# A change to a kernel

A Trainium2 kernel in raw Bass. Each change is traced through the code before it is run; then its result is given, and at the end why.

## The inputs

From the reference program:

~~~python
kernel_name = 'mk_xattn_ffn_d2_seqx_r8_0e7dd9'
~~~

The reference program's inputs, by name, type and shape:

~~~text
x: float32 [4, 256, 256]
ctx_1024: float32 [4, 256, 128]
L0_xattn_in_proj_w: float32 [256, 128]
L0_xattn_conv_w: float32 [256, 1, 4]
L0_xattn_conv_b: float32 [256]
L0_xattn_x_proj_w: float32 [40, 256]
L0_xattn_dt_proj_w: float32 [256, 8]
L0_xattn_dt_proj_b: float32 [256]
L0_xattn_A_log: float32 [256, 16]
L0_xattn_D: float32 [256]
L0_ffn_W_up: float32 [16, 448, 256]
L0_ffn_W_gate: float32 [16, 448, 256]
L0_ffn_W_down: float32 [16, 256, 448]
L0_ffn_gate_inp: float32 [16, 256]
L1_xattn_in_proj_w: float32 [256, 128]
L1_xattn_conv_w: float32 [256, 4]
L1_xattn_conv_b: float32 [256]
L1_xattn_x_proj_w: float32 [40, 256]
L1_xattn_dt_proj_w: float32 [256, 8]
L1_xattn_dt_proj_b: float32 [256]
L1_xattn_A_log: float32 [256, 16]
L1_xattn_D: float32 [256]
L1_ffn_w_gate: float32 [256, 64]
L1_ffn_w_shared_up: float32 [256, 128]
L1_ffn_w_shared_down: float32 [64, 256]
L1_ffn_w_up: float32 [64, 256, 64]
L1_ffn_w_down: float32 [64, 32, 256]
~~~

## The kernel

This version passes the check below. Parts that the changes do not touch are left out, as marked.

~~~python
from contextlib import ExitStack
import concourse.bass as bass
from concourse import mybir
ALU = mybir.AluOpType
ACT = mybir.ActivationFunctionType
F32 = mybir.dt.float32
F32R = mybir.dt.float32r
BF16 = mybir.dt.bfloat16
AX_X = mybir.AxisListType.X
P = 128
BANK = 512
class Stage:
    def __init__(self, sem):
        self.sem, self.n = sem, 0
    def mark(self, ins, by=1):
        ins.then_inc(self.sem, by)
        self.n += by
        return self.n
def build(nc, x, ctxT, in_projT, ssm_par, x_projT, dt_projT, gate0T, up0T, down0T,
# ... lines 20 to 22 left out
    TOK = B * L
    TT = TOK // P
    C = x.shape[1]
    KC = C // P
    DI = in_projT.shape[2]
    ND = DI // P
    NS = 16
    DR = dt_projT.shape[1]
    HALF = TOK // 2
# ... lines 32 to 35 left out
    TOPK0 = 4
# ... lines 37 to 41 left out
    RING = 2
    STEPS = 2 * NS
    NB = (TOPK0 * TOK + E0 * (P - 1)) // P
# ... lines 45 to 48 left out
    with ExitStack() as ctx:
# ... lines 50 to 53 left out
        ps = ctx.enter_context(nc.psum_tensor("ps", [P, 8, BANK], F32))
        ident = sb("ident", [P, P])
        sel3 = sb("sel3", [P, 2 * NS], BF16)
        tri = sb("tri", [P, 2, P], BF16)
        sel64 = sb("sel64", [P, NG * P], BF16)
        xs = sb("xs", [P, TT, C])
# ... lines 60 to 63 left out
        alog = sb("alog", [P, NL, ND, NS])
# ... lines 65 to 72 left out
        negA = sb("negA", [P, NL, ND, NS])
# ... lines 74 to 77 left out
        dA = sb("dA", [P, RING, ND, HALF])
        dBu = sb("dBu", [P, RING, ND, HALF])
        hs = sb("hs", [P, RING, ND, HALF])
        hC = sb("hC", [P, RING, ND, HALF])
        xn_rows = hs[:, :, :, :].rearrange("p r d t -> p (r d t)").rearrange("p (j c) -> p j c", c=C)
        Csb = sb("Csb", [P, RING, HALF])
        Bsb = sb("Bsb", [P, RING, HALF])
        stats = sb("stats", [P, TT, 6])
        mv = sb("mv", [P, TT, 2])
        rstd = sb("rstd", [P, TT])
# ... lines 88 to 106 left out
        slot_f = sb("slot_f", [P, TOPK0, TT])
        slot_u = sb("slot_u", [P, TOPK0, TT], mybir.dt.uint32)
        wk = sb("wk", [P, TOPK0, TT])
# ... lines 110 to 120 left out
        zero = ysb[:, 0, :]
# ... lines 122 to 126 left out
        bcd = nc.dram_tensor("bcd", (2, STEPS + RING, HALF), F32, kind="Internal").ap()
        GR = 4
        GN = grp1.shape[2]
        with (nc.sbuf_tensor("ug0", [P, WR, KC, 2 * H0], F32) as ug0, nc.sbuf_tensor("dn0", [HP, WR, HK, C], F32) as dn0,
              nc.sbuf_tensor("u", [P, ND, TOK], F32) as u, nc.sbuf_tensor("du", [P, ND, TOK], F32) as du,
              nc.sbuf_tensor("y1", [P, ND, TOK], F32) as y1):
            xb = y1[:, 0, :]
            z0 = y1
# ... lines 135 to 144 left out
        s_gk = [sem(f"s_gk{k}") for k in range(TOPK0 - 1)]
        s_gj = [sem(f"s_gj{j}") for j in range(TT)]
        s_scat = [sem(f"s_scat{k}") for k in range(TOPK0)]
        s_zero, ranks_in, rows_stored = sem("s_zero"), sem("ranks_in"), sem("rows_stored")
        s_g1 = [sem(f"s_g1{i}") for i in range(GR)]
        s_store = sem("s_store")
        pe_s, act_s, dve_s, pool_s = Stage(sem("pe_s")), Stage(sem("act_s")), Stage(sem("dve_s")), Stage(sem("pool_s"))
        b_ready, c_ready = sem("b_ready"), sem("c_ready")
        da_ready, csb_ready = sem("da_ready"), sem("csb_ready")
        dbu_done, scan_done = sem("dbu_done"), sem("scan_done")
        hc_done, y_done = sem("hc_done"), sem("y_done")
        s_bcd = sem("s_bcd")
        s_b, s_c = ([sem(f"s_{n}{q}") for q in range(RING)] for n in "bc")
        w_loaded = sem("w_loaded")
        x_turned, xdT_ready = sem("x_turned"), sem("xdT_ready")
        up_done, th_done, p_done, h_done = sem("up_done"), sem("th_done"), sem("p_done"), sem("h_done")
        h_turned, hT_ready, dn_done, y_evac = sem("h_turned"), sem("hT_ready"), sem("dn_done"), sem("y_evac")
        da1, dbu1, scan1, hc1, add1 = (sem(n) for n in ("da1", "dbu1", "scan1", "hc1", "add1"))
        s_comb = sem("s_comb")
        g_g, g_v, g_w, g_th, g_p, g_q, g_h, g_dn, g_hhi, g_hlo, g_whi, g_wlo = (sem(f"g_{n}") for n in
            ("g", "v", "w", "th", "p", "q", "h", "dn", "hhi", "hlo", "whi", "wlo"))
        block = ctx.enter_context(nc.Block())
        x_t = x.rearrange("(j p) c -> p j c", p=P)
# ... lines 168 to 185 stand in the diff
            return i * BODY + c
        def per(i, c, ring):
            return i * (BODY // ring) + c // ring
        BODIES = 2 * NS // BSTEP
        SLOTS = (NB - LEAD + BODY - 1) // BODY * BODY + LEAD
        def bodies(eng, body):
            for h in range(2):
                first = h * BODIES // 2
                with eng.Fori(first, first + BODIES // 2) as i:
                    body(i, h, (i - first) * BSTEP)
            with eng.Fori(BODIES, (SLOTS - LEAD) // BODY) as i:
                body(i, None, None)
        @block.sync
        def _(sp):
            sp.dma_start(ctx_sb[:, 0:HALF], ctxT[:, 0:HALF]).then_inc(s_in[0], 16)
            sp.dma_start(inp[:, :, :], in_projT.rearrange("k p d -> p k d")).then_inc(s_in[0], 16)
            sp.dma_start(par[:, :, :, :], ssm_par[:, :, :, 0:8]).then_inc(s_par, 16)
            sp.dma_start(ctx_sb[:, HALF:TOK], ctxT[:, HALF:TOK]).then_inc(s_ctx, 16)
            sp.dma_start(xs[:, :, :], x_t).then_inc(s_in[3], 16)
            sp.dma_start(alog[:, :, :, :], ssm_par[:, :, :, 8:8 + NS]).then_inc(s_in[1], 16)
            sp.dma_start(xpr[:, :, :, :], x_projT).then_inc(s_in[1], 16)
            sp.dma_start(dtp_w[:, :, :], dt_projT.rearrange("k r d -> r k d")).then_inc(s_in[1], 16)
            sp.dma_start(ident[:, :], ident_in).then_inc(s_in[2], 16)
# ... lines 209 to 216 left out
            sp.wait_ge(dve_s.sem, DVE["zero"])
            sp.dma_start(xd.rearrange("(b p) c -> p b c", p=P), zero[:, :].unsqueeze(1).to_broadcast([P, NB + 1 + RING, C])).then_inc(s_zero, 16)
# ... lines 219 to 223 left out
            sp.dma_start(yd.rearrange("(b p) c -> p b c", p=P), zero[:, :].unsqueeze(1).to_broadcast([P, NB, C])).then_inc(s_zero, 16)
# ... lines 225 to 228 left out
            for k in range(TOPK0):
# ... lines 230 to 249 left out
            for h in range(2):
                tiles = slice(h * TT // 2, (h + 1) * TT // 2)
                sp.wait_ge(dve_s.sem, DVE[f"out{h}"])
                sp.dma_start(out_t[:, tiles, :], xs[:, tiles, :]).then_inc(s_store, 16)
            sp.wait_ge(s_store, 32)
        @block.tensor
        def _(pe):
            def mark(ins, name):
                assert PE[name] == pe_s.n + 1, name
                pe_s.mark(ins)
            def project_in(k, h):
                for d in range(ND):
                    ins = pe.matmul(ps[:, 2 * d + h, :], inp[:, k, d * P:(d + 1) * P],
                                    ctx_sb[:, h * HALF:(h + 1) * HALF], start=True, stop=True)
                return ins
            def prep0():
                pe.wait_ge(s_in[0], 32)
                mark(project_in(0, 0), "xin0_0")
                pe.wait_ge(s_ctx, 16)
                mark(project_in(0, 1), "xin0_1")
                pe.wait_ge(s_in[1], 48)
                for h in range(2):
                    pe.wait_ge(dve_s.sem, DVE[f"u0_{h}"])
                    for d in range(ND):
                        ins = pe.matmul(ps[:, 4 + h, :], xpr[:, 0, d, :], u[:, d, h * HALF:(h + 1) * HALF],
                                        start=(d == 0), stop=(d == ND - 1))
                    mark(ins, f"xdbl0_{h}")
                for h in range(2):
                    pe.wait_ge(act_s.sem, AC[f"bc0_{h}"])
                    for d in range(ND):
                        ins = pe.matmul(ps[:, 2 * d + h, :], dtp_w[:, 0, d * P:(d + 1) * P],
                                        dtlo[:, h * HALF:(h + 1) * HALF], start=True, stop=True)
                    mark(ins, f"dtp0_{h}")
            def xdbl1(h):
                pe.wait_ge(act_s.sem, AC["xdbl1_0"] if h else AC["th_u1_1"])
                pe.wait_ge(dve_s.sem, DVE["u1"])
                for d in range(ND):
                    ins = pe.matmul(ps[:, 7, :], xpr[:, 1, d, :], u[:, d, h * HALF:(h + 1) * HALF],
                                    start=(d == 0), stop=(d == ND - 1))
                mark(ins, f"xdbl1_{h}")
            def dtp1(d, h):
                before = ("xdbl1_1", "v1_0_0", "v1_0_1", "v1_1_0")[2 * d + h]
                pe.wait_ge(act_s.sem, AC[before])
                mark(pe.matmul(ps[:, 7, :], dtp_w[:, 1, d * P:(d + 1) * P], xb[0:DR, h * HALF:(h + 1) * HALF],
                               start=True, stop=True), f"dtp1_{d}_{h}")
            def rep(h, n, q, S):
                rhs = bc3[:, h * HALF:(h + 1) * HALF]
# ... lines 297 to 300 left out
                pe.matmul(ps[:, 6 + q, :], sel3[:, bass.ds(n + NS, 1)].to_broadcast([P, P]), rhs,
                          start=True, stop=True).then_inc(c_ready, 1)
            def ysum(h, q, S):
                pe.wait_ge(hc_done, S + RING + 1)
                for d in range(ND):
                    ins = pe.matmul(ps[:, 2 * h + d, :], ident[:, :], hC[:, q, d, :],
                                    start=False, stop=True, skip_group_check=True)
                ins.then_inc(y_done, 1)
            def mixer0():
                pe.wait_ge(dve_s.sem, DVE["bc0_1"])
                for q in range(RING):
                    rep(0, q, q, q)
                pe.wait_ge(dve_s.sem, DVE["consts"])
                pe.wait_ge(dve_s.sem, DVE["max0_1"])
                for h in range(2):
                    for d in range(ND):
                        ins = pe.matmul(ps[:, 2 * h + d, :], diagD[:, d, :],
                                        u[:, d, h * HALF:(h + 1) * HALF], start=True, stop=True)
                    mark(ins, f"y_init{h}")
                for h in range(2):
                    base = h * NS
                    with pe.Fori(1, NS // RING) as j:
                        for q in range(RING):
                            rep(h, j * RING + q, q, base + j * RING + q)
                            ysum(h, q, base + j * RING + q - RING)
# ... lines 326 to 342 stand in the diff
                        for c in range(KC):
                            ins = pe.transpose(ps[:, 2 * h + c, (j % 4) * P:(j % 4 + 1) * P],
                                               xn_rows[:, j, c * P:(c + 1) * P],
                                               ident[:, :])
                    mark(ins, f"xnT{k}_{h}")
            def logits(k, gate, E):
                pe.wait_ge(s_in[4], 6 * 16)
                for h in range(2):
                    pe.wait_ge(act_s.sem, AC[f"xnT{k}_{h}"])
                    for j in range(TT // 2):
                        t = (h * TT // 2 + j) * P
                        for c in range(KC):
                            ins = pe.matmul(ps[:, 4 + h, j * E:(j + 1) * E], xnT[:, c, t:t + P], gate[:, c, :],
                                            start=(c == 0), stop=(c == KC - 1))
                    mark(ins, f"logit{k}_{h}")
            def table(t, i, c, high):
                return pe.value_load(t[0:1, bass.ds(nth(i, c), 1)], min_val=0, max_val=high)
            ug_flat = ug0[:, :, :, :].rearrange("p w k n -> p (w k n)")
            dn_flat = dn0[:, :, :, :].rearrange("p w k n -> p (w k n)")
            def expert_of(i, c):
                if not has(i, c):
                    return None
                return table(blk_need, i, c, E0), table(blk_ring, i, c, WR - 1)
            def up(i, c, held, w):
# ... lines 367 to 376 left out
            def turn_x(i, c):
# ... lines 378 to 382 left out
                for kc in range(KC):
                    ins = pe.transpose(ps[:, 6, kc * P:(kc + 1) * P], xd_sb[:, c % RING, kc * P:(kc + 1) * P], ident[:, :])
                ins.then_inc(x_turned, 1)
            def turn_h(i, c):
# ... lines 387 to 391 left out
                for m in range(HK):
                    ins = pe.transpose(ps[0:HP, 4, m * P:(m + 1) * P], hx[:, c % 2, m * HP:(m + 1) * HP], ident[:, :])
# ... lines 394 to 413 left out
            def ffn0():
# ... lines 415 to 420 left out
                pe.wait_ge(act_s.sem, AC["xin1"])
# ... lines 422 to 435 left out
            def shared_up1():
                for h in range(2):
                    for c in range(KC):
                        ins = pe.matmul(ps[:, 6 + h, :], shu[:, c, :], xnT[:, c, h * HALF:(h + 1) * HALF],
# ... lines 440 to 455 left out
            def up1(q, h, n):
                if n is not None:
                    pe.wait_ge(g_p, n)
                for part, done in ((0, g_g), (1, g_v)):
                    if part == 1 and n is not None:
                        pe.wait_ge(g_q, n)
                    ins = parts(ps[:, 4 + part, :], w_hi, w_lo, x_hi, x_lo,
                                [((slice(None), q % RING, slice((2 * c + part) * P, (2 * c + part + 1) * P)),
                                  (slice(None), c, slice(h * HALF, (h + 1) * HALF))) for c in range(KC)], True)
# ... lines 465 to 467 left out
                pe.matmul(ps[:, 6, :], selr[:, q % RING, :], w_of[:, h * HALF:(h + 1) * HALF],
                          start=True, stop=True).then_inc(g_w, 1)
            def down1(q, h, n):
                pe.wait_ge(g_hlo, n)
                for t in range(4):
                    j = 4 * h + t
                    ins = parts(ps[:, j // 2, (j % 2) * C:(j % 2 + 1) * C], h_hi, h_lo, w_hi, w_lo,
                                [((slice(None), h, slice(t * P, (t + 1) * P)),
                                  (slice(None), q % RING, slice(4 * P, 4 * P + C)))], False)
                ins.then_inc(g_dn, 1)
            def ffn1():
                pe.wait_ge(pool_s.sem, POOL["xlo1_1"])
# ... lines 480 to 505 left out
            prep0()
            pe.sem_inc(y_done, RING)
# ... lines 508 to 512 left out
            mark(project_in(1, 1), "xin1")
# ... lines 514 to 519 left out
            pe.wait_ge(dve_s.sem, DVE["route1"])
            for h in range(2):
                for j in range(4):
                    ins = pe.transpose(ps[:, 6 + h, j * P:(j + 1) * P],
                                       w2x[:, 4 * h + j, :, :].rearrange("p a e -> p (a e)"), ident[:, :])
# ... lines 525 to 527 left out
        def _(act):
            def mark(ins, name):
                assert AC[name] == act_s.n + 1, name
                act_s.mark(ins)
            def prep0():
                halves = [slice(h * HALF, (h + 1) * HALF) for h in range(2)]
                act.wait_ge(dve_s.sem, DVE["hpar"])
                for h, t in enumerate(halves):
                    act.wait_ge(pe_s.sem, PE[f"xin0_{h}"])
                    for d in range(ND):
                        ins = act.activation(u[:, d, t], ps[:, 2 * d + h, :], ACT.Identity, scale=hpar[:, 0, d, 3:4],
                                             bias=hpar[:, 0, d, 4:5])
                    mark(ins, f"tap0_{h}")
                for h, t in enumerate(halves):
                    act.wait_ge(dve_s.sem, DVE[f"conv0_{h}"])
                    mark(act.activation(t0[:, :, t], u[:, :, t], ACT.Tanh), f"th_u0_{h}")
                for h, t in enumerate(halves):
                    act.wait_ge(pe_s.sem, PE[f"xdbl0_{h}"])
                    act.activation(dtlo[:, t], ps[0:DR, 4 + h, :], ACT.Copy)
                    mark(act.activation(bc3[:, t], ps[:, 4 + h, :], ACT.Copy), f"bc0_{h}")
                for h, t in enumerate(halves):
                    act.wait_ge(pe_s.sem, PE[f"dtp0_{h}"])
                    for d in range(ND):
                        ins = act.activation(t1[:, d, t], ps[:, 2 * d + h, :], ACT.Abs, bias=par[:, 0, d, 5:6])
                    mark(ins, f"abs0_{h}")
                    act.wait_ge(act_s.sem, AC[f"abs0_{h}"])
                    mark(act.activation(t0[:, :, t], t1[:, :, t], ACT.Exp, scale=-1.0), f"e0_{h}")
                    if h == 0:
                        act.wait_ge(dve_s.sem, DVE["zh0"])
                        mark(act.activation(gate_th[:, :, :], z0[:, :, :], ACT.Tanh), "zth0")
                for h, t in enumerate(halves):
                    act.wait_ge(act_s.sem, AC[f"e0_{h}"])
                    mark(act.activation(t1[:, :, t], t0[:, :, t], ACT.Ln, bias=1.0), f"ln0_{h}")
            def mixer0():
                for h in range(2):
                    if h == 1:
                        act.wait_ge(pool_s.sem, POOL["delta0_1"])
                    base = h * NS
                    with act.Fori(0, NS // RING) as j:
# ... lines 567 to 574 left out
            def decay(k, h, n, q):
                for d in range(ND):
                    ins = act.activation(
                        dA[:, q, d, :].rearrange("p (b l) -> p b l", b=2)[:, :, 1:L],
                        delta[:, d, h * HALF:(h + 1) * HALF].rearrange("p (b l) -> p b l", b=2)[:, :, 1:L],
                        ACT.Exp, scale=negA[:, k, d, bass.ds(n, 1)])
                return ins
            def take_xn(k):
                for h in range(2):
                    act.wait_ge(pe_s.sem, PE[f"xnT{k}_{h}"])
                    mark(act.activation(xnT[:, :, h * HALF:(h + 1) * HALF], ps[:, 2 * h:2 * h + 2, :], ACT.Copy), f"xnT{k}_{h}")
# ... lines 586 to 588 left out
            prep0()
            mark(act.activation(negA[:, 1, :, :], alog[:, 1, :, :], ACT.Exp), "negA1")
            act.wait_ge(dve_s.sem, DVE["delta0_0"])
            act.sem_inc(csb_ready, RING)
            act.wait_ge(dve_s.sem, DVE["consts"])
            act.wait_ge(pool_s.sem, POOL["zero"])
# ... lines 595 to 599 left out
            def take_xin1():
                act.wait_ge(pe_s.sem, PE["xin1"])
                mark(act.activation(t0[:, :, :].rearrange("p d (h t) -> p (d h) t", h=2), ps[:, 0:4, :], ACT.Copy), "xin1")
# ... lines 603 to 605 left out
            def take_xdbl1(h):
                act.wait_ge(pe_s.sem, PE[f"xdbl1_{h}"])
                mark(act.activation(xb[:, h * HALF:(h + 1) * HALF], ps[:, 7, :], ACT.Copy), f"xdbl1_{h}")
            def take_dtp1(d, h):
                act.wait_ge(pe_s.sem, PE[f"dtp1_{d}_{h}"])
                mark(act.activation(delta[:, d, h * HALF:(h + 1) * HALF], ps[:, 7, :], ACT.Identity,
# ... lines 612 to 620 left out
            def y_start1(d):
                act.wait_ge(s_bcd, 4 * 16)
                act.wait_ge(pe_s.sem, PE["dtp1_1_1"])
                mark(act.activation(y1[:, d, :], u[:, d, :], ACT.Copy, scale=par[:, 1, d, 6:7]), f"y1_{d}")
            def load_rows(i, c):
                if isinstance(i, int):
                    act.wait_ge(ranks_in, act.value_load(blk_rank[0:1, c:c + 1], min_val=1, max_val=TOPK0))
# ... lines 628 to 658 left out
            def load_row(row, t, q):
                dst, done = ((Bsb, s_b), (Csb, s_c))[row]
                act.dma_start(dst[:, q, :], bcd[row, bass.ds(t, 1), :].to_broadcast([P, HALF])).then_inc(done[q], 16)
# ... lines 662 to 702 left out
            act.wait_ge(ranks_in, TOPK0)
# ... lines 704 to 723 left out
            for h in range(2):
                t = slice(h * HALF, (h + 1) * HALF)
# ... lines 726 to 728 left out
            for h in range(2):
                t = slice(h * HALF, (h + 1) * HALF)
                act.wait_ge(act_s.sem, AC[f"xnT1_{h}"])
                mark(act.activation(x_hi[:, :, t], xnT[:, :, t], ACT.Copy), f"xhi1_{h}")
            for h in range(2):
                act.wait_ge(pe_s.sem, PE[f"logit1_{h}"])
                mark(act.activation(r0[:, 4 * h:4 * h + 4, :].rearrange("p j e -> p (j e)"), ps[:, 4 + h, 0:4 * E1],
                                    ACT.Exp, scale=-1.0), f"ex1_{h}")
            for h in range(2):
                act.wait_ge(pe_s.sem, PE[f"sh_up{h}"])
                mark(act.activation(th[P // 2:P, h, :], ps[P // 2:P, 6 + h, :], ACT.Tanh, scale=0.5), f"sh_th{h}")
            for h in range(2):
                act.wait_ge(pe_s.sem, PE[f"wT1_{h}"])
                mark(act.activation(w_of[:, h * HALF:(h + 1) * HALF], ps[:, 6 + h, :], ACT.Copy), f"whi1_{h}")
# ... lines 743 to 766 left out
        def _(pool):
# ... lines 768 to 772 left out
            pool.memset(first1[:, :, :], 1.0).then_inc(pool_s.sem, 1)
            pool.sem_inc(hc_done, RING)
            def rstd_of(stat, tiles=slice(0, TT)):
                pool.wait_ge(dve_s.sem, DVE[stat])
                pool.wait_ge(pool_s.sem, POOL["zero"])
                pool.tensor_tensor(rstd[:, tiles], mv[:, tiles, 1], expo[:, tiles], ALU.pow).then_inc(pool_s.sem, 1)
            def times_c(q):
                return pool.tensor_tensor(hC[:, q, :, :], hs[:, q, :, :],
                                          Csb[:, q, :].unsqueeze(1).to_broadcast([P, ND, HALF]), ALU.mult)
            rstd_of("zstat0")
            t = slice(HALF, TOK)
            pool.wait_ge(dve_s.sem, DVE["w0_1"])
            pool.wait_ge(act_s.sem, AC["ln0_1"])
            pool.tensor_tensor(t1[:, :, t], t1[:, :, t], du[:, :, t], ALU.subtract).then_inc(pool_s.sem, 1)
            pool.wait_ge(pool_s.sem, POOL["l0_1"])
            pool.tensor_tensor(delta[:, :, t], delta[:, :, t], t1[:, :, t], ALU.add).then_inc(pool_s.sem, 1)
            pool.wait_ge(pool_s.sem, POOL["delta0_1"])
            pool.tensor_tensor(du[:, :, t], delta[:, :, t], u[:, :, t], ALU.mult).then_inc(pool_s.sem, 1)
            with pool.Fori(0, STEPS // RING) as i:
                for q in range(RING):
# ... lines 793 to 795 left out
                    pool.wait_ge(y_done, S + 1)
                    times_c(q).then_inc(hc_done, 1)
            for h in range(2):
                rstd_of(f"nstat0_{h}", slice(4 * h, 4 * h + 4))
            pool.wait_ge(dve_s.sem, DVE["slots0"])
            pool.wait_ge(s_zero, 32)
            for k in range(TOPK0):
# ... lines 803 to 806 left out
            for row in range(2):
                src = xb[32 + NS * row:32 + NS * (row + 1)]
                pool.dma_start(bcd[row, 0:STEPS].rearrange("(h n) t -> n h t", h=2),
                               src.rearrange("n (h t) -> n h t", h=2)).then_inc(s_bcd, 16)
                pool.dma_start(bcd[row, STEPS:STEPS + RING], src[0:RING, 0:HALF]).then_inc(s_bcd, 16)
            pool.sem_inc(hc1, RING)
            pool.wait_ge(act_s.sem, AC["y1_1"])
            for h in range(2):
                with pool.Fori(0, NS // RING) as i:
                    for q in range(RING):
                        t = i * RING + q + h * NS
                        pool.wait_ge(scan1, t + RING + 1)
                        pool.wait_ge(s_c[q], (i + h * (NS // RING)) * 16 + 16)
                        times_c(q).then_inc(hc1, 1)
                        pool.wait_ge(hc1, t + RING + 1)
                        y = y1[:, :, h * HALF:(h + 1) * HALF]
                        pool.tensor_tensor(y, y, hC[:, q, :, :], ALU.add).then_inc(add1, 1)
                        pool.wait_ge(add1, t + 1)
            pool.sem_inc(pool_s.sem, 1)
            stored = [pool.value_load(end_g[0:1, e:e + 1], min_val=3, max_val=NB + 3) for e in range(E0 - TOPK0, E0 - 1)]
            for k in range(TOPK0):
                pool.wait_ge(y_evac, stored[k] if k < TOPK0 - 1 else NB + 3)
                pool.sem_inc(rows_stored, 1)
                pool.wait_ge(rows_stored, k + 1)
                for j in range(TT):
# ... lines 832 to 838 stand in the diff
                t = slice(h * HALF, (h + 1) * HALF)
                pool.wait_ge(act_s.sem, AC[f"xhi1_{h}"])
                pool.tensor_tensor(x_lo[:, :, t], xnT[:, :, t], x_hi[:, :, t].bitcast(F32), ALU.subtract).then_inc(pool_s.sem, 1)
            with pool.Fori(0, NG // GR) as i:
                for q in range(GR):
                    pool.wait_ge(g_whi, i * GR + q + 1)
                    pool.tensor_tensor(w_lo[:, q % RING, :], g1w[:, q, :], w_hi[:, q % RING, :].bitcast(F32), ALU.subtract).then_inc(g_wlo, 1)
        @block.vector
        def _(dve):
            dch = Stage(sem("dch"))
            def link(ins):
                dch.mark(ins)
                dve.wait_ge(dch.sem, dch.n)
            def mark(ins, name, wait=False):
                assert DVE[name] == dve_s.n + 1, name
                dve_s.mark(ins)
                if wait:
                    dve.wait_ge(dve_s.sem, dve_s.n)
            def taps(k, d, dst, src):
                for s in range(1, 4):
                    ins = dve.scalar_tensor_tensor(dst[:, :, s:L], src[:, :, 0:L - s], hpar[:, k, d, 3 - s:4 - s],
                                                   dst[:, :, s:L], ALU.mult, ALU.add)
                    if s < 3:
                        link(ins)
                return ins
            halves = [slice(h * HALF, (h + 1) * HALF) for h in range(2)]
            def prep0():
                dve.wait_ge(s_in[3], 16)
                for j in range(TT // 2):
                    dve.bn_stats(stats[:, j, :], xs[:, j, :])
                for h, t in enumerate(halves):
                    dve.wait_ge(act_s.sem, AC[f"tap0_{h}"])
                    for d in range(ND):
                        ins = taps(0, d, u[:, d, t].rearrange("p (b l) -> p b l", b=2),
                                   ps[:, 2 * d + h, :].rearrange("p (b l) -> p b l", b=2))
                    mark(ins, f"conv0_{h}")
                for h, t in enumerate(halves):
                    dve.wait_ge(act_s.sem, AC[f"th_u0_{h}"])
                    mark(dve.scalar_tensor_tensor(u[:, :, t], t0[:, :, t], 1.0, u[:, :, t], ALU.add, ALU.mult), f"u0_{h}")
                norm_stats("zstat0", range(TT), TT // 2)
                constants()
                for h, t in enumerate(halves):
                    if h == 1:
                        dve.wait_ge(pool_s.sem, POOL["zr0"])
                        link(dve.tensor_scalar(rstd[:, :], rstd[:, :], 0.5, None, ALU.mult))
                        for j in range(TT):
                            ins = half_norm(z0, j)
                        mark(ins, "zh0")
                    dve.wait_ge(act_s.sem, AC[f"bc0_{h}"])
                    link(dve.tensor_tensor(du[64:P, 0, t], ps[64:P, 4 + h, :], bc3[64:P, t], ALU.subtract))
                    link(dve.tensor_copy(bc3[64:P, t], du[64:P, 0, t]))
                    mark(dve.tensor_tensor(bc3[96:P, t], du[96:P, 0, t], bc3[96:P, t], ALU.subtract), f"bc0_{h}")
                for h, t in enumerate(halves):
                    dve.wait_ge(act_s.sem, AC[f"abs0_{h}"])
                    for d in range(ND):
                        ins = dve.tensor_scalar(delta[:, d, t], ps[:, 2 * d + h, :], par[:, 0, d, 5:6], 0.0, ALU.add, ALU.max)
                    mark(ins, f"max0_{h}")
                    dve.wait_ge(act_s.sem, AC[f"e0_{h}"])
                    link(dve.tensor_scalar(du[:, :, t], t0[:, :, t], 1.0, None, ALU.add))
                    mark(dve.scalar_tensor_tensor(du[:, :, t], du[:, :, t], 1.0, t0[:, :, t], ALU.subtract, ALU.subtract), f"w0_{h}")
                t = halves[0]
                dve.wait_ge(act_s.sem, AC["ln0_0"])
                link(dve.tensor_tensor(t1[:, :, t], t1[:, :, t], du[:, :, t], ALU.subtract))
                mark(dve.tensor_tensor(delta[:, :, t], delta[:, :, t], t1[:, :, t], ALU.add), "delta0_0", True)
                mark(dve.tensor_tensor(du[:, :, t], delta[:, :, t], u[:, :, t], ALU.mult), "du0_0", True)
                dve.wait_ge(act_s.sem, AC["zth0"])
                mark(dve.scalar_tensor_tensor(gate_th[:, :, :], gate_th[:, :, :], 1.0, z0[:, :, :], ALU.add, ALU.mult), "G0")
            def conv1(d):
                dve.wait_ge(act_s.sem, AC["xin1"])
# ... lines 908 to 928 left out
            def constants():
                dve.wait_ge(s_in[2], 32)
                for d in range(ND):
                    dve.tensor_scalar(diagD[:, d, :], ident[:, :], par[:, 0, d, 6:7], None, ALU.mult)
                dve.wait_ge(act_s.sem, AC["negA"])
                dve.wait_ge(pool_s.sem, POOL["zero"])
# ... lines 935 to 937 left out
            def drive(h, q, row):
                return dve.tensor_tensor(dBu[:, q, :, :], du[:, :, h * HALF:(h + 1) * HALF],
                                         row.unsqueeze(1).to_broadcast([P, ND, HALF]), ALU.mult)
# ... lines 941 to 944 left out
            def mixer0():
                for h in range(2):
                    if h == 1:
                        dve.wait_ge(pool_s.sem, POOL["du0_1"])
                    base = h * NS
                    with dve.Fori(0, NS // RING) as j:
                        for q in range(RING):
                            S = j * RING + q + base
                            dve.wait_ge(b_ready, S + 1)
                            drive(h, q, ps[:, 4 + q, :]).then_inc(dbu_done, 1)
                            dve.wait_ge(da_ready, S + 1)
                            dve.wait_ge(dbu_done, S + RING + 1)
                            dve.wait_ge(hc_done, S + 1)
                            scan(q).then_inc(scan_done, 1)
            def norm_stats(name, tiles, seen=0):
                for j in tiles[seen:]:
                    ins = dve.bn_stats(stats[:, j, :], xs[:, j, :])
                link(ins)
                for j in tiles:
                    ins = dve.bn_aggr(mv[:, j, :], stats[:, j, :])
                link(ins)
                v = mv[:, tiles[0]:tiles[-1] + 1, 1]
                mark(dve.tensor_scalar(v, v, EPS, None, ALU.add), name)
# ... lines 968 to 982 stand in the diff
                dve.wait_ge(pool_s.sem, POOL["y1"])
                for h in range(2):
                    t = slice(h * HALF, (h + 1) * HALF)
                    link(dve.tensor_tensor(y1[:, :, t], y1[:, :, t], t0[:, :, t], ALU.mult))
                    dve.wait_ge(act_s.sem, AC[f"zth1_{h}"])
                    mark(dve.scalar_tensor_tensor(t0[:, :, t], t1[:, :, t], 1.0, y1[:, :, t], ALU.add, ALU.mult), f"yz1_{h}")
            def norm_out(k):
# ... lines 990 to 995 stand in the diff
                for h in range(2):
                    dve.wait_ge(pool_s.sem, POOL[f"nr{k}_{h}"])
                    for j in range(4 * h, 4 * h + 4):
                        ins = dve.tensor_scalar(xn_rows[:, j, :], xs[:, j, :], mv[:, j, 0:1],
                                                rstd[:, j:j + 1], ALU.subtract, ALU.mult)
                    mark(ins, f"xn{k}_{h}")
            def by_e(t, E):
                return t[:, :, :].rearrange("p j e -> p (j e)")[:, 0:TT * E].rearrange("p (j e) -> p j e", e=E)
            def flat(t, E):
                return t[:, :, :].rearrange("p j e -> p (j e)")[:, 0:TT * E]
            def pick(score, E, top, tiles=slice(0, TT)):
                for j in range(tiles.start, tiles.stop):
                    ins = dve.max(top8[:, j, :], score[:, j, :])
                link(ins)
                n = tiles.stop - tiles.start
                kth = top8[:, tiles, top - 1:top].to_broadcast([P, n, E])
                gt, eq, cum = (by_e(r, E)[:, tiles, :] for r in (r2, r1, r0))
                dve.tensor_tensor(gt, score[:, tiles, :], kth, ALU.is_gt)
                link(dve.tensor_tensor(eq, score[:, tiles, :], kth, ALU.is_equal))
                dve.tensor_reduce(need[:, tiles], gt, AX_X, ALU.add)
                at = slice(tiles.start * E, tiles.stop * E)
                link(dve.tensor_tensor_scan(flat(r0, E)[:, at], flat(first0 if E == E0 else first1, E)[:, at],
                                            flat(r1, E)[:, at], 0.0, ALU.mult, ALU.add))
                link(dve.tensor_scalar(need[:, tiles], need[:, tiles], -1.0, float(top), ALU.mult, ALU.add))
                link(dve.tensor_tensor(cum, cum, need[:, tiles].unsqueeze(2).to_broadcast([P, n, E]), ALU.is_le))
                link(dve.tensor_tensor(eq, eq, cum, ALU.mult))
                link(dve.tensor_tensor(gt, gt, eq, ALU.add))
# ... lines 1023 to 1033 stand in the diff
            link(dve.tensor_copy(flat(lg, E0).rearrange("p (h n) -> p h n", h=2), ps[:, 4:6, 0:TT // 2 * E0]))
            pick(l0, E0, TOPK0)
            mark(dve.tensor_tensor(by_e(r1, E0), l0, top8[:, :, 0:1].to_broadcast([P, TT, E0]), ALU.subtract), "lsub0")
            mark(dve.tensor_copy(flat(maskb, E0), flat(r2, E0)), "sel0")
            NE = TT * E0
            rank, place = big[:, 0:NE], big[:, NE:2 * NE]
            sel = big[:, 2 * NE:(2 + TOPK0) * NE].rearrange("p (k n) -> p k n", k=TOPK0)
            prod = big[:, (2 + TOPK0) * NE:(2 + 2 * TOPK0) * NE].rearrange("p (k n) -> p k n", k=TOPK0)
            by_sum = big[:, (2 + TOPK0) * NE:(2 + 2 * TOPK0) * NE].rearrange("p (a e) -> p a e", e=E0)
            ks = steps[:, 8:8 + TOPK0]
            def over_k(t):
                return t.unsqueeze(1).to_broadcast([P, TOPK0, NE])
            dve.wait_ge(s_in[5], 16)
            link(dve.tensor_tensor_scan(rank, flat(first0, E0), flat(r2, E0), 0.0, ALU.mult, ALU.add))
            link(dve.tensor_tensor(sel, over_k(rank), ks.unsqueeze(2).to_broadcast([P, TOPK0, NE]), ALU.is_equal))
            link(dve.tensor_tensor(sel, sel, over_k(flat(r2, E0)), ALU.mult))
            dve.wait_ge(pe_s.sem, PE["pos0"])
            cmp = prod.rearrange("p k n -> p (k n)")[:, 0:E0 * 8].rearrange("p (e m) -> p e m", m=8)
            link(dve.tensor_tensor(cmp, ps[:, 5, NE:NE + E0].unsqueeze(2).to_broadcast([P, E0, 8]),
                                   steps[:, 0:8].unsqueeze(1).to_broadcast([P, E0, 8]), ALU.is_gt))
            link(dve.tensor_reduce(nblk[:, :], cmp, AX_X, ALU.add))
            link(dve.tensor_tensor_scan(endb[:, :], first1[:, 0, 1:1 + E0], nblk[:, :], 0.0, ALU.mult, ALU.add))
            link(dve.tensor_tensor(startb[:, :], endb[:, :], nblk[:, :], ALU.subtract))
            link(dve.scalar_tensor_tensor(place.rearrange("p (j e) -> p j e", e=E0),
# ... lines 1058 to 1065 left out
            cmp = big[0:1, (2 + TOPK0) * NE:(2 + TOPK0) * NE + NBP * 8].rearrange("p (b e) -> p b e", e=8)
# ... lines 1067 to 1074 left out
            dve.tensor_scalar(blk_rank[:, 0:NBP], eb, 1.0, float(TOPK0), ALU.add, ALU.min)
            dve.tensor_scalar(end_g[:, :], endb[0:1, :], 3.0, None, ALU.add)
            NM = (E0 - 1) // WR
            cmp = big[0:1, (2 + TOPK0) * NE:(2 + TOPK0) * NE + NBP * NM].rearrange("p (b e) -> p b e", e=NM)
# ... lines 1079 to 1108 left out
                        drive(h, r % 2, Bsb[:, r % 2, :]).then_inc(dbu1, 1)
                        dve.wait_ge(dbu1, t + RING + 1)
                        dve.wait_ge(da1, t + 1)
                        dve.wait_ge(hc1, t + 1)
                        scan(r % 2).then_inc(scan1, 1)
                    hidden(i, r + LEAD)
            prepare = {1: [(u1,)], 2: [(negA1,)], 4: [(w1, 0)], 5: [(w1, 1)], 6: [(delta1,), (du1,)]}
            for d in range(ND):
                conv1(d)
            for s in range(LEAD):
                hidden(0, s)
                for f, *where in prepare.get(s, ()):
                    f(*where)
            dve.wait_ge(ranks_in, TOPK0)
            bodies(dve, body)
            for k in range(TOPK0):
                if k < TOPK0 - 1:
                    dve.wait_ge(s_gk[k], TT * 16)
                for j in range(TT):
                    if k == TOPK0 - 1:
                        dve.wait_ge(s_gj[j], 16)
                    if k:
                        dve.wait_ge(s_comb, (k - 1) * TT + j + 1)
                    dve.scalar_tensor_tensor(xs[:, j, :], gb[k][:, j, :], wk[:, k, j:j + 1], xs[:, j, :],
# ... lines 1133 to 1141 stand in the diff
                tiles = slice(4 * h, 4 * h + 4)
                dve.wait_ge(act_s.sem, AC[f"ex1_{h}"])
                link(dve.tensor_scalar(r0[:, tiles, :], r0[:, tiles, :], 1.0, None, ALU.add))
                link(dve.reciprocal(lg[:, tiles, :], r0[:, tiles, :]))
                pick(lg[:, :, :], E1, TOPK1, tiles)
            mark(dve.tensor_copy(maskb[:, :, :], r2[:, :, :]), "sel1")
            for h in range(2):
                dve.wait_ge(act_s.sem, AC[f"sh_th{h}"])
                link(dve.scalar_tensor_tensor(pg[P // 2:P, h, :], th[P // 2:P, h, :], 1.0, ps[P // 2:P, 6 + h, :], ALU.add, ALU.mult))
                mark(dve.scalar_tensor_tensor(hT[0:P // 2, h, :], pg[P // 2:P, h, :], 0.5, ps[0:P // 2, 6 + h, :], ALU.mult, ALU.mult), f"sh_h{h}")
            link(dve.tensor_tensor(r0[:, :, :], lg[:, :, :], r2[:, :, :], ALU.mult))
            link(dve.tensor_reduce(need[:, :], r0[:, :, :], AX_X, ALU.add))
            link(dve.reciprocal(need[:, :], need[:, :]))
            link(dve.tensor_tensor(r0[:, :, :], r0[:, :, :], need[:, :].unsqueeze(2).to_broadcast([P, TT, E1]), ALU.mult))
            dve.wait_ge(pe_s.sem, PE["pos1"])
            for a in range(2):
                ins = dve.scalar_tensor_tensor(w2x[:, :, a, :], ps[:, 5, :].rearrange("p (j e) -> p j e", j=TT), float(CAP),
                                               r0[:, :, :], ALU.is_lt, ALU.mult)
            mark(ins, "route1")
            for h in range(2):
                t = slice(h * HALF, (h + 1) * HALF)
                dve.wait_ge(act_s.sem, AC[f"whi1_{h}"])
                mark(dve.tensor_tensor(w_of[E1:P, t], ps[E1:P, 6 + h, :], w_of[E1:P, t].bitcast(F32), ALU.subtract), f"wlo1_{h}")
# ... lines 1165 to 1179 left out
            xf = xs[:, :, :].rearrange("p j c -> p (j c)")
# ... lines 1181 to 1184 left out
def lay_out(inp):
# ... lines 1186 to 1190 left out
    B, L, C = x.shape
# ... lines 1192 to 1195 left out
    for k in range(2):
# ... lines 1197 to 1201 left out
        for d in range(2):
            r = slice(d * P, (d + 1) * P)
# ... lines 1204 to 1240 left out
    return {
        "x": x.reshape(B * L, C), "ctxT": ctxt, "in_projT": np.stack(inpT), "ssm_par": par, "x_projT": xpr,
        "dt_projT": np.stack(dtT), "gate0T": gate0, "up0T": ug, "down0T": dT, "gate1T": gate1, "sh_upT": shu,
        "sh_down": g["L1_ffn_w_shared_down"], "grp1": grp, "ident": np.eye(P, dtype=f),
# ... lines 1245 to 1261 left out
~~~

## The check

Each version is built for the chip and then run in the instruction-level simulator with its race detector on. The run must end, and the outputs must be finite and agree with the reference within bounds. A version can fail by a data race, a semaphore race, a deadlock, NaN or inf, wrong values, a read of memory that it has not written, or a refusal by the build. The simulator fills memory that was never written with NaN and refuses most reads of bytes that still belong to an earlier tile.

## Change 1, to the kernel above

~~~diff
--- before.py
+++ after.py
@@ -168,18 +168,18 @@
         out_t = out.rearrange("(j p) c -> p j c", p=P)
         def places(*names):
             return {n: i + 1 for i, n in enumerate(" ".join(names).split())}
-        PE = places("xin0_0 xin0_1 xdbl0_0 xdbl0_1 dtp0_0 dtp0_1 y_init0 y_init1 y_all0 yT0_0 yT0_1 xnT0_0 xnT0_1 logit0_0 logit0_1 pos0 xin1",
+        PE = places("xin0_0 xin0_1 xdbl0_0 xdbl0_1 dtp0_0 dtp0_1 y_init0 y_init1 yT0_0 y_all0 yT0_1 xnT0_0 xnT0_1 logit0_0 logit0_1 pos0 xin1",
                     "xdbl1_0 xdbl1_1 dtp1_0_0 dtp1_0_1 dtp1_1_0 dtp1_1_1",
                     "yT1_0 yT1_1 xnT1_0 xnT1_1 logit1_0 logit1_1 sh_up0 sh_up1 pos1 sh_dn0 sh_dn1 wT1_0 wT1_1")
         AC = places("negA tap0_0 tap0_1 th_u0_0 th_u0_1 bc0_0 bc0_1 abs0_0 e0_0 zth0 abs0_1 e0_1 ln0_0 ln0_1 negA1 xnT0_0 xnT0_1 ex0 xin1 th_u1_0 th_u1_1 xdbl1_0 xdbl1_1",
                     "v1_0_0 v1_0_1 v1_1_0 abs1_0 e1_0 v1_1_1 abs1_1 e1_1 y1_0 ln1 y1_1",
                     "zth1_0 zth1_1 xnT1_0 xnT1_1 xhi1_0 xhi1_1 ex1_0 ex1_1 sh_th0 sh_th1 whi1_0 whi1_1")
         DVE = places("zero hpar conv0_0 conv0_1 u0_0 u0_1 zstat0 consts bc0_0 zh0 bc0_1 max0_0 w0_0 max0_1 w0_1",
-                     "delta0_0 du0_0 G0 yz0_0 yz0_1 nstat0_0 nstat0_1 xn0_0 xn0_1",
+                     "delta0_0 du0_0 G0 yz0_0 nstat0_0 yz0_1 nstat0_1 xn0_0 xn0_1",
                      "lsub0 sel0 slots0 blocks0 route0 conv1_0 conv1_1 u1 negA1 w1_0 w1_1 delta1 du1",
-                     "zstat1 zh1_0 zh1_1 yz1_0 yz1_1 nstat1_0 nstat1_1 xn1_0 xn1_1 sel1 sh_h0 sh_h1 route1",
+                     "zstat1_0 zstat1_1 zh1_0 zh1_1 yz1_0 yz1_1 nstat1_0 nstat1_1 xn1_0 xn1_1 sel1 sh_h0 sh_h1 route1",
                     "wlo1_0 wlo1_1 out0 out1")
-        POOL = places("zero zr0 l0_1 delta0_1 du0_1 nr0_0 nr0_1 y1 zr1 nr1_0 nr1_1 xlo1_0 xlo1_1")
+        POOL = places("zero zr0 l0_1 delta0_1 du0_1 nr0_0 nr0_1 y1 zr1_0 zr1_1 nr1_0 nr1_1 xlo1_0 xlo1_1")
         def has(i, c):
             return not isinstance(i, int) or 0 <= BODY * i + c < NB
         def nth(i, c):
@@ -326,17 +326,23 @@
                     for q in range(RING):
                         if h == 0:
                             rep(1, q, q, NS + q)
+                        elif q == RING - 1:
+                            turn_y(0, 0)
                         ysum(h, q, base + NS - RING + q)
                 pe.wait_ge(y_done, STEPS + RING)
                 mark(pe.matmul(ps[0:1, 4, 0:1], ident[:, 0:1], ident[:, 0:1], start=True, stop=True), "y_all0")
             def transpose_in(k):
-                for h in range(2):
+                for h in range(k == 0, 2):
+                    turn_y(k, h)
+                turn_xn(k)
+            def turn_y(k, h):
                     pe.wait_ge(dve_s.sem, DVE[f"yz{k}_{h}"])
                     for j in range(h * TT // 2, (h + 1) * TT // 2):
                         for d in range(ND):
                             ins = pe.transpose(ps[:, 4 + j // 2, (j % 2) * C + d * P:(j % 2) * C + (d + 1) * P],
                                                t0[:, d, j * P:(j + 1) * P], ident[:, :])
                     mark(ins, f"yT{k}_{h}")
+            def turn_xn(k):
                 for h in range(2):
                     pe.wait_ge(dve_s.sem, DVE[f"xn{k}_{h}"])
                     for j in range(h * TT // 2, (h + 1) * TT // 2):
@@ -832,7 +838,8 @@
                     pool.indirect_dma_start(gb[k][:, j, :], None, yd,
                                             bass.IndirectOffsetOnAxis(ap=slot_u[:, k, j:j + 1], axis=0)
                                             ).then_inc(s_gk[k] if k < TOPK0 - 1 else s_gj[j], 16)
-            rstd_of("zstat1")
+            for h in range(2):
+                rstd_of(f"zstat1_{h}", slice(4 * h, 4 * h + 4))
             for h in range(2):
                 rstd_of(f"nstat1_{h}", slice(4 * h, 4 * h + 4))
             for h in range(2):
@@ -968,15 +975,14 @@
             def half_norm(z, j):
                 return dve.tensor_scalar(z[:, j % 2, (j // 2) * L:(j // 2 + 1) * L], xs[:, j, :], mv[:, j, 0:1],
                                          rstd[:, j:j + 1], ALU.subtract, ALU.mult)
-            def times_gate0():
-                dve.wait_ge(pe_s.sem, PE["y_all0"])
-                for h in range(2):
-                    t = slice(h * HALF, (h + 1) * HALF)
+            def times_gate0(h):
+                    dve.wait_ge(y_done, NS + RING) if h == 0 else dve.wait_ge(pe_s.sem, PE["y_all0"])
+                    t = halves[h]
                     mark(dve.tensor_tensor(t0[:, :, t], ps[:, 2 * h:2 * h + 2, :], gate_th[:, :, t], ALU.mult), f"yz0_{h}")
             def times_gate1():
-                dve.wait_ge(pool_s.sem, POOL["zr1"])
-                link(dve.tensor_scalar(rstd[:, :], rstd[:, :], 0.5, None, ALU.mult))
-                for h in range(2):
+                for h in range(2):
+                    dve.wait_ge(pool_s.sem, POOL[f"zr1_{h}"])
+                    link(dve.tensor_scalar(rstd[:, 4 * h:4 * h + 4], rstd[:, 4 * h:4 * h + 4], 0.5, None, ALU.mult))
                     for j in range(4 * h, 4 * h + 4):
                         ins = half_norm(t0, j)
                     mark(ins, f"zh1_{h}", True)
@@ -990,6 +996,8 @@
                 xf = xs[:, :, :].rearrange("p j c -> p (j c)")
                 for h in range(2):
                     part = xf[:, h * 2 * BANK:(h + 1) * 2 * BANK]
+                    if k == 0:
+                        times_gate0(h)
                     dve.wait_ge(pe_s.sem, PE[f"yT{k}_{h}"])
                     link(dve.tensor_tensor(part, part, ps[:, 4 + 2 * h:6 + 2 * h, :].rearrange("p h t -> p (h t)"), ALU.add))
                     norm_stats(f"nstat{k}_{h}", range(4 * h, 4 * h + 4))
@@ -1023,11 +1031,10 @@
             mark(dve.memset(zero[:, :], 0.0), "zero")
             dve.wait_ge(s_par, 16)
             mark(dve.tensor_scalar(hpar[:, :, :, :], par[:, :, :, :], 0.5, None, ALU.mult), "hpar", True)
-            prep0()
             dve.sem_inc(dbu_done, RING)
             dve.sem_inc(scan_done, RING)
+            prep0()
             mixer0()
-            times_gate0()
             norm_out(0)
             dve.wait_ge(pe_s.sem, PE["logit0_1"])
             l0 = by_e(lg, E0)
@@ -1133,9 +1140,12 @@
                                              ALU.mult, ALU.add).then_inc(s_comb, 1)
                     if k == TOPK0 - 1 and j:
                         dve.wait_ge(s_comb, k * TT + j)
-                        dve.bn_stats(stats[:, j - 1, :], xs[:, j - 1, :])
+                        if j != TT // 2:
+                            dve.bn_stats(stats[:, j - 1, :], xs[:, j - 1, :])
+                    if k == TOPK0 - 1 and j == TT // 2:
+                        norm_stats("zstat1_0", range(TT // 2), TT // 2 - 1)
             dve.wait_ge(s_comb, TT * TOPK0)
-            norm_stats("zstat1", range(TT), TT - 1)
+            norm_stats("zstat1_1", range(TT // 2, TT), TT // 2 - 1)
             times_gate1()
             norm_out(1)
             for h in range(2):
~~~

### Trace

1. Hunks in order.
 - Places tables: `yT0_0` now precedes `y_all0` in PE; `nstat0_0` precedes `yz0_1` in DVE; `zstat1` and `zr1` are split by half.
 - PE mixer0 tail: `turn_y(0, 0)` runs at h=1, q=RING-1, before the last `ysum`. It touches t0 and banks 4 and 5.
 - PE `transpose_in` is split into `turn_y` and `turn_xn`; for k=0 only h=1 remains.
 - Pool: `rstd_of` runs per half for `zstat1_h`, on rstd and mv.
 - DVE `times_gate0(h)`: the h=0 wait becomes `y_done >= NS + RING`. It touches banks 0 to 3 and t0.
 - DVE `times_gate1`: wait and scaling of rstd per half.
 - `norm_out(0)` calls `times_gate0(h)` inside its loop.
 - DVE: `sem_inc` of dbu_done and scan_done moves ahead of `prep0()`.
 - Combine loop: bn_stats of tile 3 moves into `norm_stats("zstat1_0", ...)`.

2. Do the name counts agree with emission? PE emits y_init0, y_init1, then in the tail yT0_0, then y_all0, then yT0_1 from `range(k == 0, 2)`, which is range(1, 2) for k=0. This matches the table. DVE emits yz0_0, nstat0_0, yz0_1, nstat0_1, then xn0_0. This matches. For layer 1 it emits zstat1_0, zstat1_1, zh1_0, zh1_1. The asserts hold. `halves` is defined in the vector block before use.

3. Is the y_done wait in `times_gate0(0)` sufficient? PE adds RING=2 first, then 1 per `ysum`. The threshold is 16+2=18, so 16 sums are complete, S=0 to 15, all of h=0 and all into banks 0 and 1 (`2 * h + d`). From then on the sums go to banks 2 and 3. DVE reads `ps[:, 0:2, :]`, so no bank is shared with the running sums. All increments of y_done come from PE in program order, and the matmuls complete in order as the Trainium skill's TensorE page states. This closes. t0 half 0 was last read by ACT `ln0_0`, on which DVE waited in prep0.

4. Can the tail deadlock? The PE tail at h=1 issues `ysum(1, 0, 30)`, then waits for yz0_0. DVE reaches yz0_0 after its mixer0, whose last trip S=31 needs hc_done >= 32. hc_done starts at 2, so that is 30 products, S=0 to 29. Pool's product for S=29 needs y_done >= 30, meaning 28 sums. PE has issued up to S=29 before the tail at h=1. Scan S=31 does not need the last sum. Pool's product S=31 needs y_done >= 32, meaning 30 sums, S=0 to 29, also issued. No cycle appears in the printed waits.

5. Do banks 4 and 5 come free before `turn_y(0, 0)`? They held B rows, written by `rep` and read by DVE `drive(h, q, ps[:, 4 + q, :])`. The last drive, S=31, precedes DVE's scan, which waits `dbu_done >= S + RING + 1` = 34, hence all 32 drives are done. yz0_0 comes later on DVE. PE waits on yz0_0, so the transposes land after those reads. This closes.

6. Who touches banks 4 and 5 after `turn_y(0, 0)`? The transposes for j=0,1 go to bank 4 and for j=2,3 to bank 5. For j=0, d=0 the columns are 0 to 127 of bank 4, all partitions. The unchanged lines next on PE are `ysum(1, 1, 31)`, `pe.wait_ge(y_done, STEPS + RING)`, and `mark(pe.matmul(ps[0:1, 4, 0:1], ident[:, 0:1], ident[:, 0:1], start=True, stop=True), "y_all0")`. This matmul writes partition 0, bank 4, column 0, the first word of the just-made transpose, with ident[:,0] dotted with itself, which is 1.0.

7. Who reads that word? In `norm_out(0)`, h=0, DVE waits `PE["yT0_0"]`, then adds `ps[:, 4:6, :]` into xs. Question: does anything place the read before or after the y_all0 matmul?
 - DVE waits only on yT0_0, which is counted before y_all0. `PE["y_all0"]` is awaited only in `times_gate0(1)`, after the read.
 - PE, between the yT0_0 mark and the matmul, waits `hc_done >= 31 + RING + 1` = 34 and `y_done >= 34`. hc_done 34 comes from Pool's product S=31, which follows DVE's scan 31, before yz0_0. y_done is PE's own.
 Neither wait depends on the DVE add. In the old order the dummy matmul preceded the transposes, and PE waited on yz0_0, itself after y_all0, so this word was safe then. Here the matmul and the read are unordered on one address, and also on one bank and quadrant. The Trainium skill's PSUM page says that a TensorE write and a VectorE access on the same bank and quadrant at once collide, with no arbitration.

8. Timing of step 7: after yT0_0, PE has two 512-column matmuls and the two waits of step 7, while DVE starts a read of 1024 columns over banks 4 and 5. Overlap is plausible. If the matmul comes first, xs[0, 0, 0] gains 1.0 instead of the transposed value, a wrong value for one token. Either way, the pair has no ordering.

9. Moved sem_inc: dbu_done becomes 2 before prep0. Could PE's first `rep` into banks 4 and 5 outrun prep0's reads? `mixer0` on PE waits `DVE["bc0_1"]`, after DVE's last reads of banks 4 and 5 and after ACT's bc0_1. `y_init` waits `max0_1`, which follows ACT's abs0_1. ACT's mixer follows its own `delta0_0` and `consts` waits. The waits inside `rep` are left out. The printed waits cover these buffers.

10. Split statistics: at k=3, j=4, `s_comb >= 28` means tile 3 is combined; `norm_stats("zstat1_0", range(4), 3)` takes tile 3 and aggregates 0 to 3. j=5, 6, 7 take tiles 4, 5, 6, and the final call takes tile 7. Pool computes rstd[:, 0:4] and then 4:8, and DVE waits zr1_0 and zr1_1 before scaling each. All are disjoint halves.

11. Weighing: the counts, the thresholds and the layer-1 split hold, and no deadlock is visible. The fault is the dummy `y_all0` matmul in bank 4 against DVE's read of the transposed half. The missing order exists on every schedule, so the race detector should name it before any value comparison; the clobbered word is a second consequence of the same fault. The forecast is a data race.

Verdict before the run: it fails with a data race (chance of passing: 4 in 100).

### Result

The version failed with a data race.

~~~text
PsumBankConflict: PSUM bank conflict (core 0): PE WRITE(ps) and the earlier DVE READ(ps) both use PSUM bank 4, partitions 0-31, and nothing orders them: the earlier instruction is DVE instruction #131 and engine PE is only synchronized with DVE instructions through #130.
Prior Instruction I-5210 : DVE TensorTensor wait:S[pe_s]>=9 out=[dt.float32@xs_set:[[2048, 128], [1, 1024]]] in=[dt.float32@xs_set:[[2048, 128], [1, 1024]], dt.float32@ps_set+2048:[[4096, 128], [1, 1024]]] op=AluOpType.add  update:S[dch]++1
Current Instruction I-424 :  PE Matmult wait:S[y_done]>=34 out=[dt.float32@ps_set+2048:[[4096, 1], [1, 1]]] in=[dt.float32@ident_set:[[128, 128], [1, 1]], dt.float32@ident_set:[[128, 128], [1, 1]]] start_tensor_calc=True stop_tensor_calc=True tile_size=(128, 32) tile_position=(0, 0)  update:S[pe_s]++1
~~~

## Trying a fix

Step 7 found this fault: PE's I-424 is the `y_all0` matmul writing bank 4, and DVE's I-5210, #131, is the add released by pe_s>=9, `yT0_0`. PE is synchronized only through #130. The dummy needs a bank outside the transposed half; bank 6 awaits `yT0_1`.

~~~diff
--- before.py
+++ after.py
@@ -331,5 +331,5 @@
                         ysum(h, q, base + NS - RING + q)
                 pe.wait_ge(y_done, STEPS + RING)
-                mark(pe.matmul(ps[0:1, 4, 0:1], ident[:, 0:1], ident[:, 0:1], start=True, stop=True), "y_all0")
+                mark(pe.matmul(ps[0:1, 6, 0:1], ident[:, 0:1], ident[:, 0:1], start=True, stop=True), "y_all0")
             def transpose_in(k):
                 for h in range(k == 0, 2):
~~~

DVE reads banks 4 and 5 during the dummy, so bank 6 is disjoint. Its last C row is consumed by Pool's product 30, before `hc_done` reaches 34; ACT's copy is likely ordered through `csb_ready`, whose waits are left out. `yT0_1` later overwrites the word in PE order, and DVE reads after that. Counts stay unchanged. The main risk is a fault in the split layer-1 statistics that this stop hid. Chance of passing: 86 in 100.

The patched version passed the check.

The run confirms that with the dummy in bank 6 the version passes this check, the split layer-1 statistics included, though no run tested that hunk alone; the patched version was not run on a chip. The patch cures the fault without adding order, and gives up no overlap and no part of the change. The forecast's ordering through `csb_ready` is a guess at left-out lines, marked likely. Bank 7, also rewritten by `yT0_1`, would likely have served as well, by the same argument, which rests on the same left-out waits; it was not run.

## Why change 1 failed

The rule that decides is the one on the Trainium skill's PSUM page: a TensorE write and a VectorE read of one bank and quadrant need an order between them.

Before the change the dummy matmul preceded the transposes: the yz0_0 multiply waited for `y_all0`, the transposes waited for that multiply, and the add waited for them.

A chip would be exposed too. Overlap raises PSUM_COLLISION and may give wrong read data; a matmul that lands first leaves 1.0 in the word for `xs[0, 0, 0]`. Whether they overlap in time was not run.

The trace in hindsight. Steps 6 and 7 decided it and hold. The value damage of step 8 was not run; in the patched version the dummy no longer writes bank 4, so neither consequence remains. Step 9 rested partly on waits left out of `rep`; the early `sem_inc` lines stay in the patched version, as do the 18-count wait, the tail order of step 4 and the split statistics of step 10, so the pass settles those for the check only.

To carry over. When work that fills a PSUM bank is moved earlier on PE, check every write to the same bank and quadrants that now follows it, dummy marker matmuls included, for a wait that covers the other engine's read of the new contents.
